# Moving one state group's C product per time tile from the Vector engine to GpSimd, with the semaphore counts, carry read and matmul order around it

A Trainium2 kernel in raw Bass, reviewed for correctness before it was run.

## The reference

~~~python
import numpy as np
import jax
import jax.numpy as jnp
def _softmax(x, axis=-1):
    return jax.nn.softmax(x, axis=axis)
def _gelu(x):
    return jax.nn.gelu(x, approximate=True)
def _silu(x):
    return jax.nn.silu(x)
def _sigmoid(x):
    return jax.nn.sigmoid(x)
def _layernorm(x, axis=-1, eps=1e-05):
    m = jnp.mean(x, axis=axis, keepdims=True)
    v = jnp.var(x, axis=axis, keepdims=True)
    return (x - m) / jnp.sqrt(v + eps)
def _scatter_add(tgt, idx, src, axis=0):
    return tgt.at[idx].add(src)
def _segment_sum(src, seg, n):
    return jax.ops.segment_sum(src, seg, n)
kernel_name = 'mk_seq_postln_d1_jaxref_r4_e660eb'
def setup_inputs(seed: int=0):
    np.random.seed(seed)
    _w = jnp.asarray
    def _L0_attn_setup():
        import jax, jax.numpy as jnp
        import numpy as np
        import math
        EPS = 1e-05
        K = 4
        N = 16
        def _causal_depthwise_conv(x, w, b):
            c = x.shape[-1]
            y = jax.lax.conv_general_dilated(x, w, window_strides=(1,), padding=[(K - 1, 0)], dimension_numbers=('NWC', 'WIO', 'NWC'), feature_group_count=c)
            return y + b
        key = jax.random.key(seed)
        b, l, d = (1, 512, 256)
        di = 2 * d
        dt_rank = math.ceil(d / 16)
        ks = jax.random.split(key, 8)
        s = 0.02
        return {'x': jax.random.normal(ks[0], (b, l, d), jnp.float32), 'norm_scale': jnp.ones((d,), jnp.float32), 'w_in': jax.random.normal(ks[1], (d, 4 * d), jnp.float32) * s, 'conv_w': jax.random.normal(ks[2], (K, 1, di), jnp.float32) * 0.2, 'conv_b': jnp.zeros((di,), jnp.float32), 'A_log': jax.random.normal(ks[3], (di, N), jnp.float32) * 0.5, 'D': jax.random.normal(ks[4], (di,), jnp.float32) * 0.1, 'w_xproj': jax.random.normal(ks[5], (di, dt_rank + 2 * N), jnp.float32) * s, 'w_dt': jax.random.normal(ks[6], (dt_rank, di), jnp.float32) * s, 'b_dt': jnp.zeros((di,), jnp.float32), 'w_out': jax.random.normal(ks[7], (di, d), jnp.float32) * s}
    _L0_attn_in = _L0_attn_setup()
    def _L0_ffn_setup():
        import jax, jax.numpy as jnp
        import numpy as np
        D, H, O, E, TOPK = (256, 1024, 256, 8, 2)
        B, S = (4, 256)
        key = jax.random.key(seed)
        ks = jax.random.split(key, 12)
        std = 0.02
        return {'hidden_states': jax.random.normal(ks[0], (B, S, D), dtype=jnp.float32), 'norm_weight': jnp.ones((D,), dtype=jnp.float32), 'router_w': jax.random.normal(ks[1], (E, D), dtype=jnp.float32) * std, 'sw1': jax.random.normal(ks[2], (D, H), dtype=jnp.float32) * (1.0 / np.sqrt(D)), 'sb1': jnp.zeros((H,), dtype=jnp.float32), 'sw2': jax.random.normal(ks[3], (H, O), dtype=jnp.float32) * (1.0 / np.sqrt(H)), 'sb2': jnp.zeros((O,), dtype=jnp.float32), 'ew1': jax.random.normal(ks[4], (E, D, H), dtype=jnp.float32) * (1.0 / np.sqrt(D)), 'eb1': jnp.zeros((E, H), dtype=jnp.float32), 'ew2': jax.random.normal(ks[5], (E, H, O), dtype=jnp.float32) * (1.0 / np.sqrt(H)), 'eb2': jnp.zeros((E, O), dtype=jnp.float32)}
    _L0_ffn_in = _L0_ffn_setup()
    _d = {'L0_attn_x': _L0_attn_in['x'], 'L0_attn_norm_scale': _L0_attn_in['norm_scale'], 'L0_attn_w_in': _L0_attn_in['w_in'], 'L0_attn_conv_w': _L0_attn_in['conv_w'], 'L0_attn_conv_b': _L0_attn_in['conv_b'], 'L0_attn_A_log': _L0_attn_in['A_log'], 'L0_attn_D': _L0_attn_in['D'], 'L0_attn_w_xproj': _L0_attn_in['w_xproj'], 'L0_attn_w_dt': _L0_attn_in['w_dt'], 'L0_attn_b_dt': _L0_attn_in['b_dt'], 'L0_attn_w_out': _L0_attn_in['w_out'], 'L0_ffn_norm_weight': _L0_ffn_in['norm_weight'], 'L0_ffn_router_w': _L0_ffn_in['router_w'], 'L0_ffn_sw1': _L0_ffn_in['sw1'], 'L0_ffn_sb1': _L0_ffn_in['sb1'], 'L0_ffn_sw2': _L0_ffn_in['sw2'], 'L0_ffn_sb2': _L0_ffn_in['sb2'], 'L0_ffn_ew1': _L0_ffn_in['ew1'], 'L0_ffn_eb1': _L0_ffn_in['eb1'], 'L0_ffn_ew2': _L0_ffn_in['ew2'], 'L0_ffn_eb2': _L0_ffn_in['eb2']}
    _x0 = _d['L0_attn_x']
    _d['L0_attn_x'] = jax.random.normal(jax.random.fold_in(jax.random.key(seed), 1), (4, 1024, 256), dtype=_x0.dtype)
    del _x0
    return _d
def reference(L0_attn_x, L0_attn_norm_scale, L0_attn_w_in, L0_attn_conv_w, L0_attn_conv_b, L0_attn_A_log, L0_attn_D, L0_attn_w_xproj, L0_attn_w_dt, L0_attn_b_dt, L0_attn_w_out, L0_ffn_norm_weight, L0_ffn_router_w, L0_ffn_sw1, L0_ffn_sb1, L0_ffn_sw2, L0_ffn_sb2, L0_ffn_ew1, L0_ffn_eb1, L0_ffn_ew2, L0_ffn_eb2):
    def _L0_attn_ref(x, norm_scale, w_in, conv_w, conv_b, A_log, D, w_xproj, w_dt, b_dt, w_out):
        import jax, jax.numpy as jnp
        import numpy as np
        import math
        EPS = 1e-05
        K = 4
        N = 16
        def _causal_depthwise_conv(x, w, b):
            c = x.shape[-1]
            y = jax.lax.conv_general_dilated(x, w, window_strides=(1,), padding=[(K - 1, 0)], dimension_numbers=('NWC', 'WIO', 'NWC'), feature_group_count=c)
            return y + b
        dt_rank = w_dt.shape[0]
        h = x * jax.lax.rsqrt(jnp.mean(x * x, axis=-1, keepdims=True) + EPS) * norm_scale
        h = h @ w_in
        xs, res = jnp.split(h, 2, axis=-1)
        res = jax.nn.silu(res)
        xs = jax.nn.silu(_causal_depthwise_conv(xs, conv_w, conv_b))
        proj = xs @ w_xproj
        delta, B, C = jnp.split(proj, [dt_rank, dt_rank + N], axis=-1)
        delta = jax.nn.softplus(delta @ w_dt + b_dt)
        A = -jnp.exp(A_log)
        deltaA = jnp.exp(delta[..., None] * A)
        deltaBx = (delta * xs)[..., None] * B[:, :, None, :]
        def combine(e_i, e_j):
            a_i, b_i = e_i
            a_j, b_j = e_j
            return (a_i * a_j, a_j * b_i + b_j)
        _, ys = jax.lax.associative_scan(combine, (deltaA, deltaBx), axis=1)
        y = jnp.einsum('blcn,bln->blc', ys, C)
        out = (y + xs * D) * res
        return x + out @ w_out
    def _L0_ffn_ref(hidden_states, norm_weight, router_w, sw1, sb1, sw2, sb2, ew1, eb1, ew2, eb2):
        import jax, jax.numpy as jnp
        import numpy as np
        D, H, O, E, TOPK = (256, 1024, 256, 8, 2)
        B, S = (4, 256)
        b, s, d = hidden_states.shape
        var = jnp.mean(jnp.square(hidden_states), axis=-1, keepdims=True)
        normed = hidden_states * jax.lax.rsqrt(var + 1e-08) * norm_weight
        shared = jnp.maximum(normed @ sw1 + sb1, 0.0) @ sw2 + sb2
        flat = normed.reshape(-1, d)
        T = flat.shape[0]
        probs = jax.nn.sigmoid(flat @ router_w.T)
        scores, idx = jax.lax.top_k(probs, TOPK)
        w = scores / (jnp.sum(scores, axis=-1, keepdims=True) + 1e-06)
        comb = jnp.zeros((T, E), dtype=flat.dtype)
        comb = comb.at[jnp.arange(T)[:, None], idx].add(w)
        h = jnp.maximum(jnp.einsum('td,edh->teh', flat, ew1) + eb1[None, :, :], 0.0)
        eo = jnp.einsum('teh,eho->teo', h, ew2) + eb2[None, :, :]
        routed = jnp.einsum('teo,te->to', eo, comb)
        return shared + routed.reshape(b, s, -1)
    x = L0_attn_x
    x = _layernorm(x + _L0_attn_ref(x, L0_attn_norm_scale, L0_attn_w_in, L0_attn_conv_w, L0_attn_conv_b, L0_attn_A_log, L0_attn_D, L0_attn_w_xproj, L0_attn_w_dt, L0_attn_b_dt, L0_attn_w_out), axis=-1)
    x = _layernorm(x + _L0_ffn_ref(x, L0_ffn_norm_weight, L0_ffn_router_w, L0_ffn_sw1, L0_ffn_sb1, L0_ffn_sw2, L0_ffn_sb2, L0_ffn_ew1, L0_ffn_eb1, L0_ffn_ew2, L0_ffn_eb2), axis=-1)
    return x
_drawn_inputs = setup_inputs
def setup_inputs(seed=0):
    import zlib
    import numpy as np
    out = dict(_drawn_inputs(seed))
    spreads = {'L0_attn_norm_scale': (1.0, 0.6),
     'L0_attn_conv_b': (0.0, 0.8),
     'L0_attn_b_dt': (0.0, 0.8),
     'L0_ffn_norm_weight': (1.0, 0.2),
     'L0_ffn_sb1': (0.0, 0.1),
     'L0_ffn_sb2': (0.0, 0.1),
     'L0_ffn_eb1': (0.0, 0.1),
     'L0_ffn_eb2': (0.0, 0.1)}
    factors = {'L0_attn_w_in': 8.0,
     'L0_attn_conv_w': 8.0,
     'L0_attn_A_log': 8.0,
     'L0_attn_D': 8.0,
     'L0_attn_w_xproj': 8.0,
     'L0_attn_w_dt': 8.0,
     'L0_attn_w_out': 8.0}
    for name, (base, spread) in spreads.items():
        noise = np.random.default_rng([zlib.crc32(name.encode()), seed]).standard_normal(out[name].shape)
        drawn = base * np.exp(spread * noise) if base else spread * noise
        out[name] = jnp.asarray(drawn.astype(out[name].dtype))
    for name, factor in factors.items():
        out[name] = (out[name] * factor).astype(out[name].dtype)
    return out
~~~

## The kernel before

This version passed the check below.

Parts that the change does not touch are left out, as marked.

~~~python
from contextlib import ExitStack
import concourse.bass as bass
from concourse import mybir
ALU = mybir.AluOpType
ACT = mybir.ActivationFunctionType
F32 = mybir.dt.float32
I32 = mybir.dt.int32
U32 = mybir.dt.uint32
AX_X = mybir.AxisListType.X
ds = bass.ds
P = 128
TC = 512
NSUB = TC // P
class Chain:
    def __init__(self, eng, sem):
        self.eng, self.sem, self.before, self.n = eng, sem, 0, 0
    def start(self, before):
        self.before, self.n = before, 0
    def done(self, instruction):
        instruction.then_inc(self.sem, 1)
        self.n += 1
        return self
    def wait(self):
        self.eng.wait_ge(self.sem, self.before + self.n)
def build(nc, x, norm_scale, w_in, conv_w, conv_b, A_log, D_skip, w_xproj, w_dt, b_dt, w_out,
          norm_weight, router_w, sw1, sb1, sw2, sb2, ew1, eb1, ew2, eb2, out):
    NB, L, D = x.shape
    T = NB * L
    NT = T // TC
    HALVES = L // TC
    NSUBS = T // P
    DI = w_in.shape[1] // 2
    CH = DI // P
    N = A_log.shape[1]
    R = w_dt.shape[0]
    K = conv_w.shape[0]
    DC = D // P
    E, H = eb1.shape
    HC = H // P
    O = ew2.shape[2]
    TOPK = 2
    MC = 2 * CH
    NR = 4
    GJ = P // NR
    NF = N * GJ // P
    NG = N // NF
    NQ = CH * NF
    assert HALVES == 2 and D == O
    REGION = T + P
    NBLK = (TOPK * T + E * (P - 1)) // P
    SPARE = NBLK - TOPK * T // P
    ROWS = E * REGION + SPARE * P
    xt = x.rearrange("b l d -> (b l) d")
    ot = out.rearrange("b l d -> (b l) d")
    bc_dram = nc.dram_tensor("bc_dram", [2, 2 * N, TC], F32).ap()
    ud_dram = nc.dram_tensor("ud_dram", [2, CH, P, 2, TC], F32).ap()
    acc_dram = nc.dram_tensor("acc_dram", [T, O], F32).ap()
    ROW = D + 4
    rows_dram = nc.dram_tensor("rows_dram", [ROWS, ROW], F32).ap()
    CON = T + 2
    con_dram = nc.dram_tensor("con_dram", [TOPK * CON, O], F32).ap()
# ... lines 62 to 74 left out
    with ExitStack() as whole:
        def sem(name):
            return whole.enter_context(nc.semaphore(name))
        def alloc(ctx):
            return lambda name, shape, dt=F32: ctx.enter_context(nc.sbuf_tensor(name, shape, dt))
# ... lines 80 to 99 left out
        SE = NSUB * E
# ... lines 101 to 123 left out
        psH = whole.enter_context(nc.psum_tensor("psH", [P, NR, TC], F32))
        psA = whole.enter_context(nc.psum_tensor("psA", [P, 2, TC], F32))
        psP = whole.enter_context(nc.psum_tensor("psP", [P, 2, TC], F32))
# ... lines 127 to 132 left out
        NX = 4
        X = big[:, half:].rearrange("p (n r t) -> p n r t", n=NX, r=NR)
# ... lines 135 to 210 left out
        bcw_done = sem("bcw_done")
        b_here = [sem(f"b_here{i}") for i in range(NF)]
        c_here = [sem(f"c_here{i}") for i in range(NF)]
        xs_ready = sem("xs_ready")
        res_ready = sem("res_ready")
        sp_act = sem("sp_act")
        sp_pool = sem("sp_pool")
        u_ready = sem("u_ready")
        ud_out = [sem(f"ud_out{i}") for i in range(2)]
        rep_here = [sem(f"rep_here{i}") for i in range(2)]
        bx_ready = sem("bx_ready")
        dA_ready = sem("dA_ready")
        scan_done = sem("scan_done")
        carry_done = sem("carry_done")
        hc_ready = sem("hc_ready")
        y_acc = sem("y_acc")
        z_done = sem("z_done")
        s_c2 = sem("s_c2")
        s_base = sem("s_base")
        s_rw = sem("s_rw")
        s_w2 = sem("s_w2")
        s_w3 = sem("s_w3")
        s_passed = sem("s_passed")
        rwT_full = sem("rwT_full")
        rwT_ready = sem("rwT_ready")
        xr_here = sem("xr_here")
        x_here = [sem(f"x_here{i}") for i in range(2)]
        d_link = sem("d_link")
        v_ready = sem("v_ready")
        p_link = sem("p_link")
        n1_ready = sem("n1_ready")
# ... lines 242 to 278 left out
        PE_STEPS = {0: ([("D", 2, 0)], [("D", 3, 0), ("I", 7, 0)]),
# ... lines 280 to 294 left out
        PE_FIRST = [("T", 0), ("T", 1), ("I", 0), ("I", 1), ("C", 0), ("I", 2), ("C", 1), ("I", 3), ("C", 2), ("C", 3),
                    ("X", 0), ("D", 0), ("D", 1)]
        LAST = ([("O", 0, NT - 1), ("O", 1, NT - 1)] +
# ... lines 298 to 301 left out
        def pe_step(k, n):
# ... lines 303 to 307 left out
            if k >= NT:
                parts = ([], LAST if (k, n) == (NT, 0) else [])
            return parts
        ORDER = [(0, use) for use in PE_FIRST]
        for k in range(NT + 2):
            for n in range(NQ):
                for part in pe_step(k, n):
                    ORDER += [(t, (use, i)) for use, i, t in part if use != "N"]
        PLACE = {at: i for i, at in enumerate(ORDER)}
        USES = len(ORDER)
        assert len(PLACE) == USES
        def bank_of(k, use):
            return PLACE[k, use] % 2
        def pwait(eng, k, use):
            eng.wait_ge(p_full, PLACE[k, use] + 1)
            return psP[:, bank_of(k, use), :]
        def evacuated(eng, k, *uses):
            for use in uses:
                eng.wait_ge(p_free[bank_of(k, use)], PLACE[k, use] // 2 + 1)
        def products(Q, r):
            return Q * NR + r + 1
        def summed(Q):
            return Q + 1
        def settled(eng):
            eng.sem_inc(s_passed, 1)
        def after(eng, sem, count):
            if not isinstance(count, int) or count > 0:
                eng.wait_ge(sem, count)
        def stage1_over(eng):
            for i in range(2):
                eng.wait_ge(p_free[i], (USES + 1 - i) // 2)
        def stage3_over(eng):
            for i in range(2):
                eng.wait_ge(eo_out[i], 16 * ((NBLK + 1 - i) // 2))
        W1_DMAS = 4
        SETUP2 = 8
        PAIRS = HC // 2
        PER_HALF = PAIRS
        UPS = 2 * PAIRS
        SCATTERS = 16 * TOPK * NSUB
        @block.gpsimd
        def _(pool):
            nc.gpsimd.memset(ident[:], 0.0).then_inc(s_const, 1)
            pool.wait_ge(s_const, 1)
            nc.gpsimd.affine_select(out=ident[:], in_=ident[:], compare_op=ALU.not_equal, fill=1.0, base=0,
                                    pattern=[[-1, P]], channel_multiplier=1).then_inc(s_const, 1)
# ... lines 354 to 363 left out
            nc.gpsimd.iota(blk_no[:], pattern=[[1, NBLK]], base=0, channel_multiplier=0,
                           allow_small_or_imprecise_dtypes=True).then_inc(s_c2, 1)
            pool.wait_ge(s_c2, 1)
            nc.gpsimd.affine_select(out=tri[:], in_=tri[:], compare_op=ALU.is_gt, fill=0.0, base=0,
                                    pattern=[[1, P]], channel_multiplier=-1).then_inc(s_c2, 1)
            def input_chunk(k, c):
                g, j = k * CH + c, c % 2
                pool.wait_ge(sp_act, 6 * (g // 2) + 6)
                evacuated(pool, k, ("D", c))
                nc.gpsimd.tensor_tensor(spe[:, j], spe[:, j], ud[:, j, 0], ALU.subtract).then_inc(sp_pool, 1)
                nc.gpsimd.tensor_tensor(spr[:, j], spr[:, j], ud[:, j, 1], ALU.add).then_inc(sp_pool, 1)
                pool.wait_ge(sp_pool, 3 * g + 2)
                nc.gpsimd.tensor_tensor(ud[:, j, 0], spr[:, j], spe[:, j], ALU.add).then_inc(sp_pool, 1)
                pool.wait_ge(sp_pool, 3 * g + 3)
                pool.wait_ge(xs_ready, k + 1)
                nc.gpsimd.tensor_tensor(ud[:, j, 1], ud[:, j, 0], xs[:, k % 2, c], ALU.mult).then_inc(u_ready, 1)
            def input_step(k, q):
                c, f = q // NF, q % NF
                g, Q = k * CH + c, k * NQ + q
                if f == 0:
                    pool.wait_ge(rep_here[g % 2], 64 * (g // 2 + 1))
                if c == 0:
                    pool.wait_ge(b_here[f], 64 * (k + 1))
                if Q >= NX:
                    pool.wait_ge(y_acc, summed(Q - NX))
                nc.gpsimd.tensor_tensor(X[:, Q % NX], rep[:, g % 2, 1],
                                        B4[:, f:f + 1, :].broadcast_to([P, NR, TC]),
                                        ALU.mult).then_inc(bx_ready, 1)
            link = Chain(pool, p_link)
            def roots(k):
                pool.wait_ge(v_ready, k + 1)
                nc.gpsimd.tensor_scalar(spread[:, 0, 1], mv[:, :, 1], 1e-5, None, ALU.add)
                link.done(nc.gpsimd.tensor_scalar(spread[:, 1, 1], mv[:, :, 1], 1e-5, 1e-8, ALU.add, ALU.mult)).wait()
                link.done(nc.gpsimd.tensor_tensor(spread[:, 0, 0], spread[:, 1, 1], mv[:, :, 1], ALU.add)).wait()
                link.done(nc.gpsimd.tensor_tensor(spread[:, 2], spread[:, 0],
                                                  less_half[:, 0:2 * NSUB].rearrange("p (a s) -> p a s", a=2),
                                                  ALU.pow)).wait()
                link.done(nc.gpsimd.tensor_tensor(nbias[:, k % 2, 0], mv[:, :, 0], spread[:, 2, 0], ALU.mult))
                link.done(nc.gpsimd.tensor_tensor(spread[:, 1, 0], spread[:, 0, 0], spread[:, 2, 0], ALU.mult)).wait()
                nc.gpsimd.tensor_scalar(nbias[:, k % 2, 0], nbias[:, k % 2, 0], -1.0, None, ALU.mult).then_inc(nb_ready, 1)
                nc.gpsimd.tensor_tensor(nbias[:, k % 2, 1], spread[:, 1, 0], spread[:, 2, 1], ALU.mult).then_inc(n1_ready, 1)
            def choose(k):
                pool.wait_ge(best_ready, k + 1)
                after(pool, scattered, SCATTERS * k)
                link.done(nc.gpsimd.tensor_copy(chosen[:], best_no[:, :, 0:TOPK]))
                link.done(nc.gpsimd.tensor_tensor(wsum[:, 0], best[:, :, 0], best[:, :, 1], ALU.add)).wait()
                numbers = chosen[:].rearrange("p s j -> p j s").unsqueeze(3).broadcast_to([P, TOPK, NSUB, E])
                experts = exp_no.rearrange("p (s e) -> p s e", s=NSUB).unsqueeze(1).broadcast_to([P, TOPK, NSUB, E])
                link.done(nc.gpsimd.tensor_tensor(top[:, 0:TOPK], experts, numbers, ALU.subtract))
                link.done(nc.gpsimd.tensor_scalar(wsum[:, 1], wsum[:, 0], 1e-6, None, ALU.add)).wait()
                link.done(nc.gpsimd.tensor_scalar(top[:, 0:TOPK], top[:, 0:TOPK], 0.0, None, ALU.is_equal)).wait()
                nc.gpsimd.tensor_tensor(top[:, TOPK], top[:, 0], top[:, 1], ALU.add).then_inc(sel_ready, 1)
                link.done(nc.gpsimd.tensor_tensor(wsum[:, 2], wsum[:, 1], less_one[:], ALU.pow)).wait()
                nc.gpsimd.tensor_tensor(xrow[:, k % 2, :, D:D + 2], best[:, :, 0:TOPK],
                                        wsum[:, 2].unsqueeze(2).broadcast_to([P, NSUB, TOPK]), ALU.mult)
                nc.gpsimd.tensor_copy(xrow[:, k % 2, :, D + 3], chosen[:, :, 0])
            def place(k):
                evacuated(pool, k, ("P", 0))
                slots = pk[:, 2 * SE:3 * SE].rearrange("p (s e) -> p s e", s=NSUB)
                link.done(nc.gpsimd.tensor_tensor(pick[:], top[:, 0:TOPK],
                                                  slots.unsqueeze(1).broadcast_to([P, TOPK, NSUB, E]), ALU.mult)).wait()
                for w in (4, 2, 1):
                    link.done(nc.gpsimd.tensor_tensor(pick[:, :, :, 0:w], pick[:, :, :, 0:w], pick[:, :, :, w:2 * w],
                                                      ALU.add)).wait()
                nc.gpsimd.tensor_copy(slots_now[:], pick[:, :, :, 0]).then_inc(rows_ready, 1)
            def scatter(k, part):
                pool.wait_ge(rows_ready, k + 1)
                pool.wait_ge(nrm_ready, 2 * k + 2)
                settled(pool)
                for at in range(2 * part, 2 * part + 2):
# ... lines 434 to 437 left out
            SCATTER_AT = {4: 0, 5: 1, 6: 2, 8: 3}
            nc.gpsimd.memset(less_half[:], -0.5).then_inc(s_half, 1)
            nc.gpsimd.memset(less_one[:], -1.0).then_inc(s_half, 1)
            pool.wait_ge(s_half, 2)
            pool.wait_ge(s_ms, 1)
            nc.gpsimd.tensor_tensor(rstd1[:, 0:NSUB], rstd1[:, 0:NSUB], less_half[:, 0:NSUB],
                                    ALU.pow).then_inc(s_rstd, 1)
            pool.wait_ge(s_ms, 2)
            nc.gpsimd.tensor_tensor(rstd1[:, NSUB:], rstd1[:, NSUB:], less_half[:, NSUB:],
                                    ALU.pow).then_inc(s_rstd, 1)
            pool.wait_ge(u_ready, 1)
            pool.sem_inc(sp_pool, 3)
            input_chunk(0, 1)
            pool.wait_ge(rwT_full, 1)
            for k in range(NT):
                for q in range(NQ):
                    input_step(k, q)
                    if q in (4, 6):
                        input_chunk(k, q // 2)
                    if k >= 2 and q == 3:
                        place(k - 2)
                    if k >= 2 and q in SCATTER_AT:
                        scatter(k - 2, SCATTER_AT[q])
                    if k >= 1 and q == 7:
                        roots(k - 1)
                    if k >= 1 and q == 15:
                        choose(k - 1)
                    if q in (13, 14) and k + 1 < NT:
                        input_chunk(k + 1, q - 13)
            for k in (NT - 2, NT - 1):
                place(k)
                for part in range(TOPK * NSUB // 2):
                    scatter(k, part)
                if k == NT - 2:
                    pool.wait_ge(y_acc, NT * NQ)
                    nc.gpsimd.memset(zero[:], 0.0).then_inc(s_base, 1)
                    roots(NT - 1)
                    choose(NT - 1)
            def hand_out(i, par):
                pool.wait_ge(eo_ready, i + 1)
                settled(pool)
                nc.gpsimd.indirect_dma_start(
# ... lines 480 to 488 left out
            for k in range(NT):
                pool.wait_ge(con_here[k], TOPK * 16)
                nc.gpsimd.tensor_tensor(con[:, k, 0], con[:, k, 0], con[:, k, 1], ALU.add).then_inc(both_ready, 1)
        @block.sync
        def _(sp):
# ... lines 494 to 509 left out
            def load_b(k, f):
                sp.wait_ge(bcw_done, 16 * (k + 1))
                after(sp, bx_ready, (k - 1) * NQ + NQ - NF + f + 1)
                for i in range(NG):
                    row = i * NF + f
                    sp.dma_start(B4[i * GJ:(i + 1) * GJ, f, :],
                                 bc_dram[k % 2][row:row + 1, :].broadcast_to([GJ, TC])).then_inc(b_here[f], 16)
            def load_c(k, f):
                sp.wait_ge(bcw_done, 16 * (k + 1))
                if k:
                    sp.wait_ge(hc_ready, products(k * NQ - NF + f, NR - 1))
                for i in range(NG):
                    row = N + i * NF + f
                    sp.dma_start(C4[i * GJ:(i + 1) * GJ, f, :],
                                 bc_dram[k % 2][row:row + 1, :].broadcast_to([GJ, TC])).then_inc(c_here[f], 16)
            def store_ud(k, c):
                sp.wait_ge(u_ready, k * CH + c + 1)
# ... lines 527 to 545 left out
            def store_acc(k, h):
                sp.wait_ge(acc_done, 4 * k + 2 * h + 2)
                to = acc_dram[k * TC + h * 2 * P:k * TC + (h + 1) * 2 * P, :]
                sp.dma_start(to.rearrange("(s p) d -> p s d", p=P), ob[:]).then_inc(acc_out, 16)
            load_xr(1)
            store_bc(0)
# ... lines 552 to 592 left out
            store_acc(NT - 2, 0)
            sp.wait_ge(y_acc, NT * NQ)
            for e in range(E):
                sp.dma_start(ew2_s[:, e], ew2[e].rearrange("(c p) n -> p c n", p=P)).then_inc(s_w3, 16)
            sp.dma_start(eb2_s[:], eb2.rearrange("(a e) n -> a e n", a=1).broadcast_to([P, E, O])).then_inc(s_eb2, 16)
            store_acc(NT - 2, 1)
            sp.wait_ge(s_base, 1)
# ... lines 600 to 658 left out
        def _(act):
# ... lines 660 to 680 left out
            def read_in(k, m):
# ... lines 682 to 696 left out
                evacuated(act, k, ("I", m))
                nc.scalar.activation(halo_s[:, m, :], xraw[:, m % 2, TC:TC + K - 1], ACT.Copy).then_inc(halo_ready, 1)
            def read_conv(k, c):
                if c == 0 and k >= 2:
                    act.wait_ge(u_ready, (k - 1) * CH)
                    act.wait_ge(y_acc, (k - 1) * NQ)
                read(k, ("C", c), xs[:, k % 2, c, :], ACT.Identity, bias=vec("conv_b", c))
            def log_and_exp():
# ... lines 705 to 769 left out
            ACT_STEPS = {(0, 0): [(relu_up, -2, 5)], (0, 2): [(read_slots, -2)], (0, 3): [(dt_in, 0, 2)],
# ... lines 771 to 786 left out
                         (14, 0): [(relu_up, -1, 3)], (14, 2): [(read_in, 1, 5)], (14, 3): [(norm_row, 2, 2)],
                         (15, 0): [(relu_up, -1, 4)], (15, 2): [(read_in, 1, 6)], (15, 3): [(norm_row, 2, 3)]}
            GATES_0 = {(1, 1): [(read_in, 0, 4)], (1, 2): [(read_in, 0, 5)], (1, 3): [(read_in, 0, 6)]}
            GATES_1 = {(2, 0): [(read_in, 0, 7)]}
            def parts(k, at):
                steps = ACT_STEPS.get(at, [])
                if k == 0:
                    steps = [step for step in steps if step != (read_in, 0, 7)]
                    steps = steps + GATES_0.get(at, []) if at[0] == 1 else GATES_1.get(at, []) + steps
                for part, d, *which in steps:
                    if 0 <= k + d < NT:
                        part(k + d, *which)
            def keep_state(Q, r):
                k, q = Q // NQ, Q % NQ
                if Q >= 0 and k % HALVES == 0:
                    last = psH[:, r, TC - 1:TC]
                    nc.scalar.activation(carry[:, q, r:r + 1], last, ACT.Copy).then_inc(carry_done, 1)
                    act.wait_ge(carry_done, (k // HALVES) * NQ * NR + q * NR + r + 1)
            def decay(k, q, r):
                c, f = q // NF, q % NF
                g, Q = k * CH + c, k * NQ + q
                if f == 0 and r == 0:
                    act.wait_ge(rep_here[g % 2], 64 * (g // 2 + 1))
                if Q:
                    act.wait_ge(hc_ready, products(Q - 1, r))
                keep_state(Q - 1, r)
                nc.scalar.activation(psH[:, r, :], rep[:, g % 2, 0, r, :], ACT.Exp,
                                     scale=A_q[:, c, r, f:f + 1]).then_inc(dA_ready, 1)
            for d in range(DC):
                read_rows(0, d)
            act.wait_ge(s_A, 16 * NG)
# ... lines 818 to 820 left out
            for c in range(CH):
# ... lines 822 to 824 left out
                evacuated(act, 0, ("C", c))
                nc.scalar.activation(xs[:, 0, c], xs[:, 0, c], ACT.Silu).then_inc(s_xs0 if c < CH - 1 else xs_ready, 1)
            log_and_exp()
            read_proj(0)
# ... lines 829 to 913 left out
        def _(dve):
            dve.wait_ge(s_ssq, NSUB)
            nc.vector.tensor_scalar(rstd1[:, 0:NSUB], rstd1[:, 0:NSUB], 1.0 / D, 1e-5, ALU.mult, ALU.add).then_inc(s_ms, 1)
            nc.vector.memset(no_halo[:], 0.0).then_inc(s_halo0, 1)
            dve.wait_ge(s_const, 2)
            nc.vector.tensor_reduce(gsum[:], ident[:].rearrange("p (i j) -> p j i", j=GJ), AX_X, ALU.add).then_inc(s_gsum, 1)
            dve.wait_ge(s_rstd, 1)
            for s in range(NSUB):
# ... lines 922 to 924 left out
            for i in range(K * CH):
                nc.vector.tensor_scalar(convd[:, i, :], ident[:], vec("conv_w", i), None, ALU.mult).then_inc(s_diag, 1)
            for c in range(CH):
                nc.vector.tensor_scalar(skipd[:, c, :], ident[:], vec("D", c), None, ALU.mult).then_inc(s_diag, 1)
            dve.wait_ge(s_xr, 16)
            for t in range(NSUB, NSUBS):
# ... lines 931 to 935 left out
            dve.wait_ge(s_bn, 2 * (NSUBS - NSUB))
            nc.vector.tensor_tensor(later, mv1[:, NSUB:, 0], mv1[:, NSUB:, 0], ALU.mult).then_inc(s_bn, 1)
            dve.wait_ge(s_bn, 2 * (NSUBS - NSUB) + 1)
            nc.vector.tensor_tensor(later, later, mv1[:, NSUB:, 1], ALU.add).then_inc(s_bn, 1)
            dve.wait_ge(s_bn, 2 * (NSUBS - NSUB) + 2)
            nc.vector.tensor_scalar(later, later, 1e-5, None, ALU.add).then_inc(s_ms, 1)
            dve.wait_ge(s_neg, 1)
            nc.vector.tensor_scalar(A_q[:], A_q[:], -1.0, None, ALU.mult).then_inc(s_neg, 1)
            dve.wait_ge(s_first, 3)
            nc.vector.tensor_tensor(spe[:, 0], spe[:, 0], ud[:, 0, 0], ALU.subtract).then_inc(s_u0, 1)
            nc.vector.tensor_tensor(spr[:, 0], spr[:, 0], ud[:, 0, 1], ALU.add).then_inc(s_u0, 1)
            dve.wait_ge(s_u0, 2)
            nc.vector.tensor_tensor(ud[:, 0, 0], spr[:, 0], spe[:, 0], ALU.add).then_inc(s_u0, 1)
            dve.wait_ge(s_u0, 3)
            dve.wait_ge(xs_ready, 1)
            nc.vector.tensor_tensor(ud[:, 0, 1], ud[:, 0, 0], xs[:, 0, 0], ALU.mult).then_inc(u_ready, 1)
            def scan(k, q, r):
                Q = k * NQ + q
                if r == 0:
                    dve.wait_ge(bx_ready, Q + 1)
                    if k % HALVES:
                        dve.wait_ge(carry_done, (k // HALVES) * NQ * NR + (q + 1) * NR)
                dve.wait_ge(dA_ready, Q * NR + r + 1)
                start = carry[:, q, r:r + 1] if k % HALVES else 0.0
                nc.vector.tensor_tensor_scan(psH[:, r, :], psH[:, r, :], X[:, Q % NX, r, :], start,
                                             ALU.mult, ALU.add).then_inc(scan_done, 1)
            def output_step(Q, r):
                f = Q % NF
                if Q % NQ < NF:
                    dve.wait_ge(c_here[f], 64 * (Q // NQ + 1))
                dve.wait_ge(scan_done, Q * NR + r + 1)
                nc.vector.tensor_tensor(X[:, Q % NX, r, :], psH[:, r, :], C4[:, f, :],
                                        ALU.mult).then_inc(hc_ready, 1)
            def gate(k, c):
                g = k * CH + c
                dve.wait_ge(y_acc, (g + 1) * NF)
                if c == 0:
                    dve.wait_ge(res_ready, k + 1)
                nc.vector.tensor_tensor(res[:, k % 2, c, :], psY, res[:, k % 2, c, :], ALU.mult).then_inc(z_done, 1)
            link = Chain(dve, d_link)
            def residual(k, j):
                src = pwait(dve, k, ("O", j)).rearrange("p (s d) -> p s d", s=2)
                if j == 0:
                    dve.wait_ge(x_here[k % 2], 16 * (k // 2 + 1))
                rows = xrow[:, k % 2, 2 * j:2 * j + 2, 0:D]
                ins = nc.vector.scalar_tensor_tensor(out=rows, in0=rows, scalar=2.0, in1=src, op0=ALU.mult, op1=ALU.add)
                ins.then_inc(p_free[bank_of(k, ("O", j))], 1)
            def stats(k, s):
# ... lines 984 to 1004 left out
            def add_rows(k, h, i):
# ... lines 1006 to 1009 left out
                nc.vector.scalar_tensor_tensor(out=ob[:, i, :], in0=xrow[:, k % 2, s, 0:D], scalar=nbias[:, k % 2, 1, s:s + 1],
                                               in1=psS[:, i * O:(i + 1) * O], op0=ALU.mult,
                                               op1=ALU.add).then_inc(acc_done, 1)
            DVE_STEPS = {(0, 3): [(gate, -1, 3)], (4, 3): [(gate, 0, 0)], (8, 3): [(gate, 0, 1)], (12, 3): [(gate, 0, 2)],
                         (2, 2): [(residual, -1, 0)], (3, 0): [(residual, -1, 1)], (2, 3): [(stats, -1, 0), (stats, -1, 1)], (3, 1): [(stats, -1, 2), (stats, -1, 3)],
# ... lines 1015 to 1048 left out
            link.done(nc.vector.tensor_tensor(cum[:], base, region[:], ALU.subtract)).wait()
            link.done(nc.vector.tensor_scalar(nblk[:], cum[:], 1.0 / P, (P - 1) / (2.0 * P), ALU.mult, ALU.add)).wait()
            link.done(nc.vector.tensor_copy(nblk_i[:], nblk[:])).wait()
            link.done(nc.vector.tensor_copy(nblk[:], nblk_i[:])).wait()
            link.done(nc.vector.tensor_tensor_scan(cum[:], ones[:, 0:E], nblk[:], 0.0, ALU.mult, ALU.add)).wait()
            i_e = blk_no[:].unsqueeze(2).broadcast_to([1, NBLK, E])
            link.done(nc.vector.tensor_tensor(passed[:, 0], i_e, cum[0:1].unsqueeze(1).broadcast_to([1, NBLK, E]),
                                              ALU.is_ge)).wait()
            link.done(nc.vector.tensor_tensor(passed[:, 1], passed[:, 0],
                                              nblk[0:1].unsqueeze(1).broadcast_to([1, NBLK, E]), ALU.mult)).wait()
            link.done(nc.vector.tensor_reduce(bexp[:, 0:2, :], passed[:], AX_X, ALU.add)).wait()
            link.done(nc.vector.tensor_tensor(bexp[:, 1, :], blk_no[:], bexp[:, 1, :], ALU.subtract)).wait()
            link.done(nc.vector.tensor_scalar(bexp[:, 1, :], bexp[:, 1, :], float(P), None, ALU.mult)).wait()
            link.done(nc.vector.scalar_tensor_tensor(out=bexp[:, 2, :], in0=bexp[:, 0, :], scalar=float(REGION),
                                                     in1=bexp[:, 1, :], op0=ALU.mult, op1=ALU.add)).wait()
            link.done(nc.vector.tensor_copy(block_row[:], bexp[:, 2, :]))
            link.done(nc.vector.tensor_copy(tail_row[:], base[0:1])).wait()
# ... lines 1066 to 1072 left out
            def add_b1(i, par):
                e = dve.value_load(block_exp[0:1, ds(i, 1)], min_val=0, max_val=E - 1)
                for a in range(2):
                    dve.wait_ge(A_done, i * 2 + (a + 1))
                    bias = vecs[:, ds(e * HC + (vec_at["eb1"] + a * (HC // 2)), HC // 2)]
                    nc.vector.tensor_tensor(hT[:, par, a * (HC // 2):(a + 1) * (HC // 2), :],
                                            psH[:, 2 * par + a, :].rearrange("p (c t) -> p c t", t=P),
                                            bias.unsqueeze(2).broadcast_to([P, HC // 2, P]),
                                            ALU.add).then_inc(hb_ready, 1)
            def hold_meta(i, par, turn):
                dve.wait_ge(xb_here[par], turn * 16 + 16)
# ... lines 1084 to 1086 left out
            def meta(i, par, turn):
# ... lines 1088 to 1096 left out
                nc.vector.scalar_tensor_tensor(out=dest[:, par, :], in0=wt[:, par, 0:1], scalar=float(CON),
                                               in1=wt[:, par, 3:4], op0=ALU.mult, op1=ALU.add).then_inc(m_link, 1)
            def add_b2(i, par, turn):
                e = dve.value_load(block_exp[0:1, ds(i, 1)], min_val=0, max_val=E - 1)
                dve.wait_ge(B_done, i + 1)
                nc.vector.tensor_tensor(eb[:, par, :], psP[:, 1, 0:O], eb2_s[:, e, :], ALU.add).then_inc(eb_ready, 1)
            hold_meta(0, 0, 0)
            add_b1(0, 0)
# ... lines 1105 to 1124 left out
            def moments4(k):
# ... lines 1126 to 1128 left out
                dve.wait_ge(both_ready, k + 1)
                link4.done(nc.vector.tensor_tensor(rows, rows, con[:, k, 0], ALU.add)).wait()
                for s in range(NSUB):
                    ins = nc.vector.bn_stats(out=st6f[:, k, s, :], in_=xall[:, k * NSUB + s, :])
# ... lines 1133 to 1135 left out
                link4.done(ins).wait()
                nc.vector.tensor_scalar(scf[:, k, 0, :], mvf[:, k, :, 1], 1e-5, None, ALU.add).then_inc(v4_ready, 1)
            def scales(k):
                dve.wait_ge(sq4_ready, k + 1)
                link4.done(nc.vector.reciprocal(scf[:, k, 2, :], scf[:, k, 1, :])).wait()
                nc.vector.scalar_tensor_tensor(out=scf[:, k, 3, :], in0=mvf[:, k, :, 0], scalar=-1.0,
                                               in1=scf[:, k, 2, :], op0=ALU.mult, op1=ALU.mult).then_inc(nb4_ready, 1)
            for k in range(NT):
                moments4(k)
# ... lines 1145 to 1148 left out
        def _(pe):
# ... lines 1150 to 1183 left out
            def x_proj(k, _):
# ... lines 1185 to 1187 left out
                for c in range(CH):
                    if k == 0:
                        pe.wait_ge(*((s_xs0, c + 1) if c < CH - 1 else (xs_ready, 1)))
                    ins = nc.tensor.matmul(dst[0:R + 2 * N, :], w_xp_s[:, c, :], xs[:, k % 2, c, :],
                                           start=(c == 0), stop=(c == CH - 1))
# ... lines 1193 to 1239 left out
            def down(k, i):
                h, p = i // PER_HALF, i % PER_HALF
                if p == 0:
                    after(pe, acc_done, 4 * k + 2 * h)
                    nc.tensor.matmul(psS.rearrange("p (i o) -> p i o", i=2), ones[0:1, :],
                                     sb2_s[:].unsqueeze(1).broadcast_to([1, 2, O]), start=True, stop=False,
                                     skip_group_check=True)
                pe.wait_ge(relu_done, k * UPS + i + 1)
                evacuated(pe, k, ("U", i))
                for j in range(2):
                    for t in range(2):
                        ins = nc.tensor.matmul(psS[:, t * O:(t + 1) * O], hT2[:, i % 2, j, t * P:(t + 1) * P],
                                               sw2_s[:, 2 * p + j, :], start=False,
                                               stop=(p == PER_HALF - 1 and j == 1), skip_group_check=True)
                ins.then_inc(o_done, 1)
            def skip(k, c):
                g = k * CH + c
                pe.wait_ge(xs_ready, k + 1)
                after(pe, z_done, g)
                nc.tensor.matmul(psY, skipd[:, c, :], xs[:, k % 2, c, :], start=True, stop=False,
                                 skip_group_check=True)
            def add_state(Q):
                g, f = Q // NF, Q % NF
                if f == 0:
                    skip(g // CH, g % CH)
                for r in range(NR):
                    pe.wait_ge(hc_ready, products(Q, r))
                    ins = nc.tensor.matmul(psY[r * GJ:(r + 1) * GJ, :], gsum[:], X[:, Q % NX, r, :],
                                           start=False, stop=(f == NF - 1), skip_group_check=True)
                ins.then_inc(y_acc, 1)
            def out_proj(k, j):
                if j == 0:
                    pe.wait_ge(z_done, (k + 1) * CH)
                dst = fill(k, ("O", j))
                for i in range(2):
                    s = 2 * j + i
                    for c in range(CH):
                        ins = nc.tensor.matmul(dst[:, i * D:(i + 1) * D], res[:, k % 2, c, s * P:(s + 1) * P],
                                               w_out_s[:, c, :], start=(c == 0), stop=(c == CH - 1))
                ins.then_inc(p_full, 1)
            WORK = {"T": transposes, "I": in_proj, "C": conv, "X": x_proj, "D": dt_proj, "O": out_proj,
                    "R": rows_up, "L": router, "P": positions, "U": up, "N": down}
            def work(part):
                for use, i, t in part:
                    WORK[use](t, i)
            for use, i in PE_FIRST:
                WORK[use](0, i)
            pe.wait_ge(s_rw, 16)
            for d in range(DC):
                ins = nc.tensor.transpose(psS[:, d * E:(d + 1) * E], rw[:, d * P:(d + 1) * P], ident[0:E, 0:E])
            ins.then_inc(rwT_full, 1)
            pe.wait_ge(s_gsum, 1)
            for k in range(NT + 2):
                for n in range(NQ):
                    first, rest = pe_step(k, n)
                    Q = k * NQ + n
                    work(first)
                    if k < NT or (k == NT and n == 0):
                        if Q:
                            add_state(Q - 1)
                    work(rest)
            stage1_over(pe)
            pe.wait_ge(table_ready, 1)
            pe.wait_ge(acc_done, 4 * NT)
            pe.wait_ge(s_w3, E * 16)
            def rows_T(i, par, turn):
                pe.wait_ge(xb_here[par], turn * 16 + 16)
                after(pe, nTb_ready, i)
                for d in range(DC):
                    ins = nc.tensor.transpose(psP[:, 0, d * P:(d + 1) * P], xb[:, par, d * P:(d + 1) * P], ident[:])
                ins.then_inc(T_done, 1)
            def expert_up(i, par, turn):
                pe.wait_ge(nTb_ready, i + 1)
                pe.wait_ge(up_here[par], turn * 16 + 16)
                for a in range(2):
                    if not isinstance(i, int) or i >= 2:
                        pe.wait_ge(hb_ready, i * 2 + (a - 3))
                    for j in range(HC // 2):
                        m = a * (HC // 2) + j
                        for d in range(DC):
                            ins = nc.tensor.matmul(psH[:, 2 * par + a, j * P:(j + 1) * P],
                                                   ew1_s[:, par, d, m * P:(m + 1) * P], nTb[:, par, d, :],
                                                   start=(d == 0), stop=(d == DC - 1))
# ... lines 1323 to 1350 left out
_INS = ['x', 'norm_scale', 'w_in', 'conv_w', 'conv_b', 'A_log', 'D', 'w_xproj', 'w_dt', 'b_dt', 'w_out']
_FFN = ['norm_weight', 'router_w', 'sw1', 'sb1', 'sw2', 'sb2', 'ew1', 'eb1', 'ew2', 'eb2']
def kernel(**inputs):
# ... lines 1354 to 1359 left out
    for name in ['L0_attn_' + n for n in _INS] + ['L0_ffn_' + n for n in _FFN]:
        a = _np.ascontiguousarray(inputs[name])
        arrays[f"in_{name}_dram"] = a
        args.append(nc.dram_tensor(f"in_{name}_dram", a.shape, _mybir.dt.from_np(a.dtype), kind="ExternalInput").ap())
    shape = inputs['L0_attn_x'].shape
    args.append(nc.dram_tensor("out_0_dram", shape, _mybir.dt.float32, kind="ExternalOutput").ap())
# ... lines 1366 to 1369 left out
~~~

## The change

The selective-scan stage is bound by the Vector engine, which runs both the scan and the multiplication by C for all 16 state groups of a tile. The change hands the C product of group `QP = 1` to GpSimd. For that group the scan writes its states from PSUM into the SBUF slot `X`, GpSimd multiplies that slot in place by `C4`, and TensorE waits on a new semaphore, `by_pool`. TensorE takes this group one step later so that GpSimd has time, and `scanned` corrects the count of `scan_done` for the scans that now signal `hc_ready`.

~~~diff
--- before.py
+++ after.py
@@ -222,8 +222,9 @@
         dA_ready = sem("dA_ready")
         scan_done = sem("scan_done")
         carry_done = sem("carry_done")
         hc_ready = sem("hc_ready")
+        by_pool = sem("by_pool")
         y_acc = sem("y_acc")
         z_done = sem("z_done")
         s_c2 = sem("s_c2")
         s_base = sem("s_base")
@@ -325,8 +326,11 @@
             for use in uses:
                 eng.wait_ge(p_free[bank_of(k, use)], PLACE[k, use] // 2 + 1)
         def products(Q, r):
             return Q * NR + r + 1
+        QP = 1
+        def scanned(Q, r):
+            return Q * NR + r + 1 - NR * ((Q + NQ - 1 - QP) // NQ)
         def summed(Q):
             return Q + 1
         def settled(eng):
             eng.sem_inc(s_passed, 1)
@@ -388,8 +392,16 @@
                     pool.wait_ge(y_acc, summed(Q - NX))
                 nc.gpsimd.tensor_tensor(X[:, Q % NX], rep[:, g % 2, 1],
                                         B4[:, f:f + 1, :].broadcast_to([P, NR, TC]),
                                         ALU.mult).then_inc(bx_ready, 1)
+            def output_step(k, q):
+                f, Q = q % NF, k * NQ + q
+                pool.wait_ge(hc_ready, products(Q, NR - 1))
+                pool.wait_ge(c_here[f], 64 * (k + 1))
+                if k % HALVES == 0:
+                    pool.wait_ge(carry_done, (k // HALVES) * NQ * NR + (q + 1) * NR)
+                nc.gpsimd.tensor_tensor(X[:, Q % NX], X[:, Q % NX], C4[:, f:f + 1, :].broadcast_to([P, NR, TC]),
+                                        ALU.mult).then_inc(by_pool, 1)
             link = Chain(pool, p_link)
             def roots(k):
                 pool.wait_ge(v_ready, k + 1)
                 nc.gpsimd.tensor_scalar(spread[:, 0, 1], mv[:, :, 1], 1e-5, None, ALU.add)
@@ -451,8 +463,10 @@
             pool.wait_ge(rwT_full, 1)
             for k in range(NT):
                 for q in range(NQ):
                     input_step(k, q)
+                    if q == QP + 2:
+                        output_step(k, QP)
                     if q in (4, 6):
                         input_chunk(k, q // 2)
                     if k >= 2 and q == 3:
                         place(k - 2)
@@ -798,9 +812,9 @@
                         part(k + d, *which)
             def keep_state(Q, r):
                 k, q = Q // NQ, Q % NQ
                 if Q >= 0 and k % HALVES == 0:
-                    last = psH[:, r, TC - 1:TC]
+                    last = (X[:, Q % NX, r] if q == QP else psH[:, r])[:, TC - 1:TC]
                     nc.scalar.activation(carry[:, q, r:r + 1], last, ACT.Copy).then_inc(carry_done, 1)
                     act.wait_ge(carry_done, (k // HALVES) * NQ * NR + q * NR + r + 1)
             def decay(k, q, r):
                 c, f = q // NF, q % NF
@@ -956,15 +970,18 @@
                     if k % HALVES:
                         dve.wait_ge(carry_done, (k // HALVES) * NQ * NR + (q + 1) * NR)
                 dve.wait_ge(dA_ready, Q * NR + r + 1)
                 start = carry[:, q, r:r + 1] if k % HALVES else 0.0
-                nc.vector.tensor_tensor_scan(psH[:, r, :], psH[:, r, :], X[:, Q % NX, r, :], start,
-                                             ALU.mult, ALU.add).then_inc(scan_done, 1)
+                to = X[:, Q % NX, r, :] if q == QP else psH[:, r, :]
+                nc.vector.tensor_tensor_scan(to, psH[:, r, :], X[:, Q % NX, r, :], start,
+                                             ALU.mult, ALU.add).then_inc(hc_ready if q == QP else scan_done, 1)
             def output_step(Q, r):
                 f = Q % NF
-                if Q % NQ < NF:
+                if Q % NQ == QP:
+                    return
+                if Q % NQ < NF or Q % NQ == QP + NF:
                     dve.wait_ge(c_here[f], 64 * (Q // NQ + 1))
-                dve.wait_ge(scan_done, Q * NR + r + 1)
+                dve.wait_ge(scan_done, scanned(Q, r))
                 nc.vector.tensor_tensor(X[:, Q % NX, r, :], psH[:, r, :], C4[:, f, :],
                                         ALU.mult).then_inc(hc_ready, 1)
             def gate(k, c):
                 g = k * CH + c
@@ -1262,9 +1279,12 @@
                 g, f = Q // NF, Q % NF
                 if f == 0:
                     skip(g // CH, g % CH)
                 for r in range(NR):
-                    pe.wait_ge(hc_ready, products(Q, r))
+                    if Q % NQ == QP:
+                        pe.wait_ge(by_pool, Q // NQ + 1)
+                    else:
+                        pe.wait_ge(hc_ready, products(Q, r))
                     ins = nc.tensor.matmul(psY[r * GJ:(r + 1) * GJ, :], gsum[:], X[:, Q % NX, r, :],
                                            start=False, stop=(f == NF - 1), skip_group_check=True)
                 ins.then_inc(y_acc, 1)
             def out_proj(k, j):
@@ -1294,9 +1314,11 @@
                     first, rest = pe_step(k, n)
                     Q = k * NQ + n
                     work(first)
                     if k < NT or (k == NT and n == 0):
-                        if Q:
+                        if Q and n != QP + 1:
+                            if n == QP + 2:
+                                add_state(Q - 2)
                             add_state(Q - 1)
                     work(rest)
             stage1_over(pe)
             pe.wait_ge(table_ready, 1)
~~~

## The check

The check is the build for the chip, then a run in the instruction-level simulator with its race detector on. The run must end, and the outputs must be finite and agree with the reference within bounds. The ways it can end:

A. it passes
B. a data race: two accesses to the same memory (SBUF, PSUM or DRAM) that nothing orders, a PSUM bank conflict among them
C. a semaphore race: a wait that different increments can meet, or an increment or clear that is not ordered with a wait and can change what the wait sees
D. deadlock or hang: instructions wait on each other for ever, whether the build finds the cycle, the simulator stops, or the run times out
E. NaN or inf turns up in an output or on the way
F. wrong values: finite, but they differ from the reference by more than the check allows
G. a read of memory that was never written or still holds another tile's data, or an access out of bounds
H. the build refuses the kernel: no space, an operand or instruction that the hardware rules do not allow, or a check of the builder such as low-precision accumulation
I. the chip stops the program with an error

## The review, before the run

Sizes: NT = 8, NQ = 16, NR = 4, NF = 4, NX = 4, HALVES = 2.

**Slot X for Q = 16k+1.**
- GpSimd fills the slot, and the scan waits `bx_ready, Q + 1`. The scan then writes in place over `in1` at equal positions, which is safe.
- ACT reads the last column in `keep_state` only after `decay` has waited `products(Q - 1, r)`.
- GpSimd overwrites after `products(Q, NR - 1)`. On even k it also waits `carry_done` at (k//2)·64 + 8, exactly the value after `keep_state(16k+1, 3)`.
- PE reads after `by_pool, Q // NQ + 1`, with one increment per k. The refill for Q+4 waits `summed(Q)`. Closed.

**scan_done.** `scanned` subtracts 4·((Q+14)//16). For q = 0 that counts k earlier skipped groups, and for q = 2 it counts k+1. Correct.

**C4.**
- The wait for f = 1 moves to q = 5 on the Vector engine, and GpSimd has its own wait for 64·(k+1).
- For the earlier readers of C4, `load_c(k+1, 1)` waits only for the product of q = 13. That follows `bx_ready` of q = 5, then `y_acc` of q = 1, then `by_pool`, so GpSimd's read is ordered before the reload.

**PE order.** At n = 2 nothing is added. At n = 3, `add_state(Q - 2)` precedes `add_state(Q - 1)`, so `y_acc` still counts in Q order. The tail at (NT, 0) adds group 127.

**Deadlock.** GpSimd stops after input 3 for scan(1,3) and decay(2,3). Neither needs input 4. Input 5 now needs PE to pass its first work of n = 3, while inputs up to 4 still let DVE and ACT run on. A cycle would need that work to wait for a DVE step at q = 5 or later, which is unlikely.

**Shapes.** `C4[:, f:f+1, :].broadcast_to([P, NR, TC])` has the form already used for B4. GpSimd touches only SBUF here.

**hc_ready: least trust.** It is one running count, and `products(Q, r)` means "the (4Q+r+1)-th increment". That held because all increments came from `output_step` in order. Now scan(16k+1, r) increments it at scan time. The meaning survives only if DVE issues output_step(16k, 3) before scan(16k+1, 0).

The Vector loop that calls both is not shown. However, `output_step(Q, r)` takes a global Q and derives its tile with `Q // NQ`, while `scan(k, q, r)` does not. `keep_state(Q - 1, r)` and `add_state(Q - 1)` have that form because they trail by a step. A product trailing its scan by one step also hides the same-engine `scan_done` wait.

With a lag of one, the order around the first boundary is out(0,2), scan(1,0), out(0,3), scan(1,1). The increments are:
- 3: out(0,2)
- 4: scan(1,0)
- 5: out(0,3)
- 6 to 8: scan(1,1) to scan(1,3)

Then `products(0, 3)` = 4 is met by scan(1,0), before out(0,3) has finished. Two waiters go early:
- decay(1,3) writes `psH[:, 3, :]` with Exp while out(0,3) still has to read it. This is a PSUM race in one bank, the kind of overlap the Trainium skill's "PSUM — Partial Sum Buffer" describes as a collision.
- `add_state(0)` at r = 3 reads `X[:, 0, 3, :]` while DVE writes it.

No later wait covers either pair. The count is right again from 5 on, so the totals balance and nothing hangs. A lag of two also breaks r = 2. If the loop drains each group's four products before the next group's first scan, the count is sound and the version passes.

All `hc_ready` increments come from one in-order engine, so this would show as a data race rather than an ambiguous semaphore.

**Numerics.** The arithmetic is unchanged. Only the product's engine moves.

Chances: A 0.38, B 0.47, C 0.03, D 0.06, E 0.01, F 0.03, G 0.01, H 0.01, I 0.00.

Forecast: B

## The result

The version failed with a data race.

~~~text
RaceCondition: Single-core race (core 0)
READ(big) without proper synchronization with prior op WRITE(big) which is DVE instruction #100, but this READ is only synchronized with DVE instructions through #99.
Prior Instruction I-5601 : DVE TensorTensor wait:S[scan_done]>=4 out=[dt.float32@big_set+9728:[[16384, 128], [1, 512]]] in=[dt.float32@psH_set+1536:[[2048, 128], [1, 512]], dt.float32@C4_set:[[2048, 128], [1, 512]]] op=AluOpType.mult  update:S[hc_ready]++1
Current Instruction I-9135 :  PE Matmult wait:S[hc_ready]>=4 out=[dt.float32@psA_set+98304:[[1024, 32], [1, 512]]] in=[dt.float32@big_set+9728:[[16384, 128], [1, 512]], dt.float32@gsum_set:[[32, 128], [1, 32]]] start_tensor_calc=False stop_tensor_calc=False tile_size=(128, 32) tile_position=(0, 96)  update:S[y_acc]++1
~~~

## The repair

A later version passed the same check. Against the failing version:

~~~diff
--- before.py
+++ after.py
@@ -319,21 +319,22 @@
         assert len(PLACE) == USES
         def bank_of(k, use):
             return PLACE[k, use] % 2
         def pwait(eng, k, use):
             eng.wait_ge(p_full, PLACE[k, use] + 1)
             return psP[:, bank_of(k, use), :]
         def evacuated(eng, k, *uses):
             for use in uses:
                 eng.wait_ge(p_free[bank_of(k, use)], PLACE[k, use] // 2 + 1)
+        QP = 1
         def products(Q, r):
-            return Q * NR + r + 1
-        QP = 1
+            swapped = {(QP - 1, NR - 1): 1, (QP, 0): -1}
+            return Q * NR + r + 1 + swapped.get((Q % NQ, r), 0)
         def scanned(Q, r):
             return Q * NR + r + 1 - NR * ((Q + NQ - 1 - QP) // NQ)
         def summed(Q):
             return Q + 1
         def settled(eng):
             eng.sem_inc(s_passed, 1)
         def after(eng, sem, count):
             if not isinstance(count, int) or count > 0:
                 eng.wait_ge(sem, count)
~~~

## Why

The fault is a running count whose increments changed order. `products(Q, r)` returned `Q * NR + r + 1`, which is right when every increment of `hc_ready` comes from the Vector engine's `output_step`, in order of Q and r.

The change made the scan of group `QP` increment the same semaphore: `.then_inc(hc_ready if q == QP else scan_done, 1)`. The first of these scans signals at scan time, while the last product of the group before it comes later in the Vector engine's stream. The totals stay at four per group, but at each tile two neighbouring increments change places.

The message gives the numbers for the first tile. The earlier instruction is a Vector product that waits `scan_done` >= 4, reads `psH` at offset 1536 = 3·512 and `C4` at offset 0. That is `output_step(0, 3)`, Vector instruction #100. The reader waits `hc_ready` >= 4 at tile position (0, 96), with 96 = 3·GJ, and reads the same address of `big`. That is `add_state(0)` at r = 3, with `products(0, 3)` = 4.

The detector says that this wait orders the reader only after #99. The products (0,0) to (0,2) account for increments 1 to 3. Apart from `output_step`, only the scan of group `QP` increments `hc_ready` in the code printed. So the fourth increment, at #99, is the first scan of group 1, and `output_step(0, 3)` gives the fifth. TensorE may therefore read `X[:, 0, 3]` while the Vector engine is still replacing it with the product.

The Vector loop itself is left out. The message together with the repair fixes this order: the product of step (0,3) comes directly after the scan of step (1,0).

The repair is in `products`. The entry `(QP - 1, NR - 1): 1` raises the count for (16k, 3) from 64k+4 to 64k+5, which is the increment that `output_step(16k, 3)` really makes. It corrects two waiters:
- `add_state(16k)` at r = 3, which is the reported pair;
- `decay` of group 16k+1 at r = 3, through `products(Q - 1, r)`. Its Exp writes `psH[:, 3, :]`, which `output_step(16k, 3)` still has to read. In the failing version nothing printed orders that pair either, but the message shown does not name it.

The entry `(QP, 0): -1` lowers the count for (16k+1, 0) from 64k+5 to 64k+4, the increment of that scan. Its printed user is `decay` of group 16k+2 at r = 0. The old value was one instruction too late, which is safe, so this entry makes the count exact and removes no race.

The other printed users keep their values. `load_c` asks for groups 12 to 15 of a tile, GpSimd's `output_step` asks for (16k+1, 3), and `add_state` of group `QP` waits on `by_pool`.

Moving `QP = 1` above `products` has no effect on the counts, and `scanned` is unchanged. The repair is a cure: each wait now names the increment made by the instruction it needs, and the repaired version passed the same check. It depends on the Vector loop keeping this one-step order.

## On a chip

By the code, yes: TensorE could sum a slot that still holds the input term instead of the product, giving finite wrong values that depend on timing, and the Exp for `psH[:, 3, :]` could meet the Vector read of the same bank. The Trainium skill's overview says engines run in parallel and are ordered only through semaphores, and its page "PSUM — Partial Sum Buffer" says two engines on one bank and quadrant at once raise a collision error and corrupt data. No chip run is shown.

## The review in hindsight

The forecast was right, and the review named the mechanism, the instruction pair and the count. The deciding step was to ask what the n-th increment of `hc_ready` stands for after the scan joined its incrementers, and then to list them in order: "4: scan(1,0)" and "5: out(0,3)". The message shows that order, with #100 as out(0,3) and the TensorE wait at 4. It also inferred the one-step lag from the forms `output_step(Q, r)` and `keep_state(Q - 1, r)`, since the loop that fixes the lag is left out.

The part on slot X relies on the same count, which the review examines further down: "ACT reads the last column in `keep_state` only after `decay` has waited `products(Q - 1, r)`". The conclusion holds, because for r = 0 the old count of 5 comes one increment after scan(1,0), so that wait was late rather than early. The repair lowers it to 4.

## What to carry to other kernels

When a second kind of instruction starts to increment a counting semaphore, list the increments in the order in which they can arrive across the boundary and check what each awaited number now stands for. Equal totals per group are not enough: here two swapped increments left every total intact and let two waits per tile pass one increment early. Where consumers trail producers by a step, the boundary between groups is the place to count. Then look up every other user of the same count function, since one wrong value can release several engines.
